# A change to a kernel

A Trainium2 kernel in raw Bass. Each change is traced through the code before it is run; then its result is given, and at the end why.

## The inputs

From the reference program:

~~~python
kernel_name = 'mk_decoder_postln_d1_seqx_r4_be45d5'
~~~

The reference program's inputs, by name, type and shape:

~~~text
x: float32 [16, 256, 256]
ctx_1024: float32 [16, 256, 256]
mask_BxS2_bk0: bool [16, 256]
L0_attn_W_in: float32 [2064, 256]
L0_attn_b_in: float32 [2064]
L0_attn_in_ln_w: float32 [256]
L0_attn_in_ln_b: float32 [256]
L0_attn_W_out: float32 [256, 512]
L0_attn_out_ln_w: float32 [256]
L0_attn_out_ln_b: float32 [256]
L0_attn_smear_factor: float32 [16]
L0_attn_log_scale: float32 [16]
L0_xattn_g1: float32 [256]
L0_xattn_b1: float32 [256]
L0_xattn_g2: float32 [256]
L0_xattn_b2: float32 [256]
L0_xattn_Wq: float32 [256, 1024]
L0_xattn_Wkv: float32 [256, 2048]
L0_xattn_Wout: float32 [1024, 256]
L0_ffn_Wr: float32 [256, 8]
L0_ffn_br: float32 [8]
L0_ffn_W1: float32 [8, 256, 1024]
L0_ffn_b1: float32 [8, 1024]
L0_ffn_W2: float32 [8, 1024, 256]
L0_ffn_b2: float32 [8, 256]
~~~

## The kernel

This version passes the check below. Parts that the changes do not touch are left out, as marked.

~~~python
from contextlib import ExitStack
import numpy as np
import concourse.bass as bass
from concourse import mybir
F32 = mybir.dt.float32
F32R = mybir.dt.float32r
U8 = mybir.dt.uint8
I32 = mybir.dt.int32
U32 = mybir.dt.uint32
ALU = mybir.AluOpType
ACT = mybir.ActivationFunctionType
AX_X = mybir.AxisListType.X
P = 128
B, S, D = 16, 256, 256
TC = S // P
KC = D // P
EPS = 1e-5
HEADS = 16
DH_A = 32
D_EXP = HEADS * DH_A
EC = D_EXP // P
HPC = P // DH_A
# ... lines 23 to 25 left out
INNER = HEADS * DH_X
XC = INNER // P
N_KEYS = 2 * S
NC = N_KEYS // P
PX_RING = 8
X_SCALE = 1.0 / float(np.sqrt(DH_X))
MASKED = -1.0e30
E, F, TOP = 8, 1024, 2
T = B * S
# ... lines 35 to 48 left out
class Signal:
    def __init__(self, sem, per, start=None):
        self.sem, self.per = sem, per
        self.start = per if start is None else start
    def at(self, b, n):
# ... lines 54 to 60 stand in the diff
    with stack:
        def sem(name):
            return stack.enter_context(nc.semaphore(name))
        def sig(name, per, start=None):
            return Signal(sem(name), per, start)
        def keep(name, shape, dt=F32):
            return stack.enter_context(nc.sbuf_tensor(name, shape, dt))
        passed = {e: sem(f"passed_{e}") for e in ("pool", "dve", "sp")}
        ident = keep("ident", [P, P])
        gates = keep("gates", [P, B + 1, TC, TOP])
        counts = keep("counts", [P, E])
        with ExitStack() as inner:
            def half(name, shape):
                return inner.enter_context(nc.sbuf_tensor(name, shape, F32))
            vx = half("x_vx", [P, NC, INNER])
            pt = half("x_pt", [P, PX_RING, N_KEYS])
            wkv_s = vx[:].rearrange("p (k h) n -> p k (h n)", k=KC)
            wq_s = pt[:, 0:KC * INNER // N_KEYS, :].rearrange("p (k h) n -> p k (h n)", k=KC)
            wox = half("wox", [P, XC, D])
            wr_s = half("wr_s", [P, KC, E])
            col = half("col", [P, 28])
# ... lines 82 to 96 stand in the diff
        def bank(name):
            return stack.enter_context(nc.psum_tensor(name, [P, 512], F32))
        win_s = wkv_s
        win_hi = sb("win_hi", [P, KC, 4 * D_EXP], F32R)
        win_lo = sb("win_lo", [P, KC, 4 * D_EXP], F32R)
# ... lines 102 to 106 left out
        onw, onb = row[:, 0:256], row[:, 256:512]
# ... lines 108 to 110 left out
        q_scale = sb("q_scale", [P, EC])
        q_bias = sb("q_bias", [P, EC])
# ... lines 113 to 118 left out
        x_raw = sb("x_raw", [P, TC, D])
        zx = sb("zx", [P, TC, D])
        xn_t = sb("xn_t", [P, KC, S])
        xn_hi = sb("xn_hi", [P, KC, S], F32R)
        xn_lo = sb("xn_lo", [P, KC, S], F32R)
# ... lines 124 to 131 left out
        q_hi = sb("q_hi", [P, EC, S], F32R)
        q_lo = sb("q_lo", [P, EC, S], F32R)
        k_hi = sb("k_hi", [P, EC, S], F32R)
        k_lo = sb("k_lo", [P, EC, S], F32R)
# ... lines 136 to 141 stand in the diff
        prob = sb("prob", [P, PROB_RING, 3 * P])
        low = sb("low", [P, HEADS, TC])
        den = sb("den", [P, HEADS, TC])
        rden = sb("rden", [P, EC, TC])
        rden_wide = sb("rden_wide", [P, TC, EC, DH_A])
        scaled_silu = sb("scaled_silu", [P, S])
# ... lines 148 to 156 stand in the diff
        mv = sb("mv", [P, len(LNS), TC, 2])
        var_eps = sb("var_eps", [P, len(LNS), TC])
        rstd = sb("rstd", [P, len(LNS), TC])
        proj = [bank(f"proj{i}") for i in range(2)]
        score = [bank(f"score{i}") for i in range(2)]
        ptb = [bank(f"ptb{i}") for i in range(2)]
        av = [bank(f"av{i}") for i in range(2)]
# ... lines 164 to 172 stand in the diff
            apart_ = [sig(f"{name}{n}", max(k for k, g in zip(NTH, (0, 1, 1)) if g == n)) for n in range(2)]
# ... lines 174 to 180 stand in the diff
        pos_steps, p_half_ready = sig("pos_steps", 4), sig("p_half_ready", 2)
        q_split, k_split = sig("q_split", 2), sig("k_split", 2)
        out_used = sig("out_used", 1)
        silu_ready = sig("silu_ready", 1, 0)
        score_filled, score_taken = sig("score_filled", HEADS), sig("score_taken", HEADS)
# ... lines 186 to 191 stand in the diff
        N_CONSTS, N_VCONSTS, N_IN, N_LATE = 10, 8 + KC, 16 * (9 + 2 * EC), 16 * 4
        xn_hi_ready, xn_split = sig("xn_hi_ready", 1), sig("xn_split", 1)
        def gate_columns(w, k):
# ... lines 195 to 200 stand in the diff
            def rows_of(nb):
                return x[nb].rearrange("(c p) d -> p c d", p=P)
            def pass_wait(s, value):
                sp.wait_ge(s.sem, value)
                sp.sem_inc(passed["sp"], 1)
            def spread_to(parts, g, sources):
# ... lines 207 to 230 stand in the diff
            w_in_rows = w_in_t.rearrange("(k p) n -> p k n", p=P)
            sp.dma_start(win_s, w_in_rows[:, :, 0:4 * D_EXP]).then_inc(in_weights, 16)
            sp.dma_start(win_y[:], w_in_rows[:, :, 4 * D_EXP:W_COLS]).then_inc(in_weights, 16)
            sp.dma_start(x_again[:], rows_of(0)).then_inc(again_loaded.sem, 16)
            sp.wait_ge(consts, N_CONSTS)
            sp.dma_start(list_dram[0:JUNK, :].rearrange("(p n) a -> p (n a)", p=P), no_token[:].rearrange("p n a -> p (n a)")).then_inc(list_zeroed, 16)
# ... lines 237 to 244 stand in the diff
            sp.dma_start(wr_s[:], wr.rearrange("(k p) n -> p k n", p=P)).then_inc(late_weights, 16)
# ... lines 246 to 259 stand in the diff
            sp.wait_ge(x_loaded.sem, x_loaded.at(B, 16))
            for g in range(HPC):
                sp.wait_ge(parts_loaded[g].sem, parts_loaded[g].at(B - 1, parts_loaded[g].per))
        @block.gpsimd
        def _(pool):
            pool.memset(ident[:], 0.0).then_inc(consts, 1)
# ... lines 266 to 281 left out
            def reciprocal_root(b, ln):
                pool.wait_ge(stats_ready[ln].sem, stats_ready[ln].at(b, NTH[ln]))
                pool.sem_inc(passed["pool"], 1)
                pool.tensor_scalar(var_eps[:, ln, :], mv[:, ln, :, 1], EPS, None, ALU.add).then_inc(var_ready[ln].sem, 1)
                pool.wait_ge(var_ready[ln].sem, var_ready[ln].at(b, NTH[ln]))
                pool.tensor_tensor(rstd[:, ln, :], var_eps[:, ln, :], minus_half[:], ALU.pow).then_inc(rstd_ready[ln].sem, 1)
            def low_q(b):
                for n in range(2):
                    m = slice(2 * n, 2 * n + 2)
                    f = QP + n
                    pool.wait_ge(proj_taken[f % 2].sem, proj_taken[f % 2].at(b, f // 2 + 1))
                    pool.tensor_tensor(q_lo[:, m, :], q_t[:, m, :], q_hi[:, m, :].bitcast(F32), ALU.subtract).then_inc(q_split.sem, 1)
            def low_k(b):
                for n in range(2):
                    m = slice(2 * n, 2 * n + 2)
                    pool.wait_ge(k_hi_ready.sem, k_hi_ready.at(b, n + 1))
# ... lines 298 to 324 stand in the diff
            for hh in range(HPC):
                act.dma_start(smls[DH_A * hh:DH_A * (hh + 1), :],
                              heads_rows[hh:hh + 1, 0:2 * EC].broadcast_to([DH_A, 2 * EC])).then_inc(in_weights, 16)
# ... lines 328 to 338 left out
            def taken(ins, f):
                ins.then_inc(proj_taken[f % 2].sem, 1)
            def filled(b, f):
                act.wait_ge(proj_filled.sem, proj_filled.at(b, f + 1))
            def exps(b, u):
# ... lines 344 to 349 left out
            def take_transposed(b, u):
                act.wait_ge(pt_filled.sem, pt_filled.at(b, u + 1))
                act.wait_ge(av_done.sem, av_done.at(b, u // EC - 1))
                nc.scalar.copy(pt[:, u % PT_RING, :], ptb[u % 2][:, 0:3 * P]).then_inc(pt_taken[u % 2].sem, 1)
            def take_xt(b):
                filled(b, XT)
                for k in range(KC):
                    ins = nc.scalar.activation(xn_t[:, k, :], proj[XT % 2][:, k * S:(k + 1) * S], ACT.Identity,
                                               bias=inb[:, k:k + 1], scale=inw[:, k:k + 1])
                taken(ins, XT)
                act.wait_ge(proj_taken[XT % 2].sem, proj_taken[XT % 2].at(b, XT // 2 + 1))
                nc.scalar.copy(xn_hi[:], xn_t[:]).then_inc(xn_hi_ready.sem, 1)
# ... lines 362 to 380 stand in the diff
                for i in range(2):
                    m = 2 * n + i
                    ins = nc.scalar.activation(k_prev[:, m, 1:S + 1], proj[f % 2][:, i * S:(i + 1) * S], ACT.Identity,
                                               bias=bk[:, m:m + 1], scale=smear[:, m:m + 1])
# ... lines 385 to 390 stand in the diff
                f = PP + n
                act.wait_ge(p_half_ready.sem, p_half_ready.at(b, n + 1))
                act.wait_ge(silu_ready.sem, silu_ready.at(b, 1))
                for i in range(2):
                    m = 2 * n + i
                    ins = nc.scalar.activation(p_tanh[:, m, :], proj[f % 2][:, i * S:(i + 1) * S], ACT.Tanh,
                                               bias=half_bp[:, m:m + 1], scale=0.5)
                taken(ins, f)
            def take_output(c):
                def part(b):
                    filled(b, WO + c)
                    act.wait_ge(out_used.sem, out_used.at(b - 1, 1))
                    taken(nc.scalar.copy(out_s[:, c, :], proj[(WO + c) % 2][:, 0:D]), WO + c)
                return part
            def projections(b):
# ... lines 406 to 432 stand in the diff
        def _(dve):
            def apart(signal, value):
                dve.wait_ge(signal.sem, value)
                dve.sem_inc(passed["dve"], 1)
            def filled(b, f):
                dve.wait_ge(proj_filled.sem, proj_filled.at(b, f + 1))
            def taken(ins, f):
# ... lines 440 to 445 stand in the diff
                ins = dve.tensor_copy(q_parts[3 * DH_A:P, g, :, :],
                                      own_rows[3 * DH_A:P, g, :].unsqueeze(2).broadcast_to([P - 3 * DH_A, EC, S]))
# ... lines 448 to 450 left out
            dve.tensor_scalar(unsmear[:], smear[:], -0.5, 0.5, ALU.mult, ALU.add).then_inc(consts_v, 1)
            dve.tensor_scalar(q_scale[:], q_scale[:], 1.0 / float(np.sqrt(DH_A)), None, ALU.mult).then_inc(consts_v, 1)
# ... lines 453 to 458 left out
            dve.tensor_scalar(half_by[:], by[:], 0.5, None, ALU.mult).then_inc(consts_v, 1)
            dve.wait_ge(consts_v, 6)
            dve.tensor_scalar(smear[:], smear[:], 0.5, 0.5, ALU.mult, ALU.add)
            dve.tensor_tensor(q_bias[:], bq, q_scale[:], ALU.mult)
            dve.tensor_tensor(k_prev[:, :, 0], unsmear[:], bk, ALU.mult).then_inc(consts_v, 1)
            for k in range(KC):
                dve.wait_ge(consts_a, 2 + k + 1)
# ... lines 466 to 480 stand in the diff
                ins.then_inc(half_stats[ln].sem, 1)
                apart(half_stats[ln], half_stats[ln].at(b, NTH[ln]))
                for c in range(TC):
                    ins = dve.bn_aggr(mv[:, ln, c, :], stat[:, ln, c, :])
                ins.then_inc(stats_ready[ln].sem, 1)
            def normalise(ln, out, src, c):
                return dve.tensor_scalar(out, src, mv[:, ln, c, 0:1], rstd[:, ln, c:c + 1], ALU.subtract, ALU.mult)
# ... lines 488 to 506 stand in the diff
                dve.tensor_copy(pos_parts[0:HEADS, :], pos[:]).then_inc(pos_steps.sem, 1)
                dve.wait_ge(pos_steps.sem, pos_steps.at(b, 3))
                dve.tensor_tensor(pos_parts[32:32 + HEADS, :], pos[:], pos_parts[0:HEADS, :].bitcast(F32),
                                  ALU.subtract).then_inc(pos_steps.sem, 1)
            def take_k(b, n):
# ... lines 512 to 521 left out
            def half_p(b, n):
# ... lines 523 to 529 left out
            def gate(b, g):
                if g == 0:
                    filled(b, WO + 1)
                dve.wait_ge(gated.sem, gated.at(b, g))
                dve.wait_ge(av_done.sem, av_done.at(b, g + 1))
# ... lines 535 to 547 stand in the diff
                dve.wait_ge(proj_taken[f % 2].sem, proj_taken[f % 2].at(b - 1, f // 2 + 1))
                dve.scalar_tensor_tensor(out=silu_p, in0=p_tanh[:], scalar=1.0, in1=p_half[:],
                                         op0=ALU.add, op1=ALU.mult).then_inc(silu_ready.sem, 1)
            def masked_scores(b, u):
                apart(pt_filled, pt_filled.at(b, u - PROB_RING + 1))
# ... lines 553 to 558 left out
            def one_over_sums(b, g):
                dve.wait_ge(exp_ready.sem, exp_ready.at(b, EC * (g + 1)))
                dve.reciprocal(rden[:], den[:, EC * g:EC * (g + 1), :]).then_inc(rden_known.sem, 1)
            def widen(b, g):
                dve.wait_ge(rden_known.sem, rden_known.at(b, g + 1))
                dve.wait_ge(av_done.sem, av_done.at(b, g))
                dve.tensor_copy(rden_wide[:], rden[:].rearrange("p m c -> p c m").unsqueeze(3).broadcast_to([P, TC, EC, DH_A])).then_inc(rden_ready.sem, 1)
            def out_stats(b):
# ... lines 567 to 629 stand in the diff
                pe.wait_ge(proj_taken[f % 2].sem, proj_taken[f % 2].at(b, f // 2))
                return proj[f % 2]
            def in_sbuf(b, f):
                pe.wait_ge(proj_taken[f % 2].sem, proj_taken[f % 2].at(b, f // 2 + 1))
# ... lines 634 to 645 left out
            def x_transposed(b):
                bk_ = free(b, XT)
                pe.wait_ge(zx_ready.sem, zx_ready.at(b, 1))
                for k in range(KC):
                    for c in range(TC):
                        ins = transpose(bk_[:, k * S + c * P:k * S + (c + 1) * P], zx[:, c, k * P:(k + 1) * P], ident[:])
                full(ins)
            def project_y(b):
                bk_ = free(b, YP)
                in_sbuf(b, XT)
# ... lines 656 to 662 stand in the diff
                if i == 1:
                    full(ins)
            def chunks_of(f0, col0):
                return [lambda b, m=m: chunk(b, f0 + m // 2, m % 2, col0 + m * P) for m in range(EC)]
# ... lines 667 to 670 left out
            def scores(b, u):
# ... lines 672 to 678 left out
                ins.then_inc(score_filled.sem, 1)
            def transposes(b, u):
                pe.wait_ge(pt_taken[u % 2].sem, pt_taken[u % 2].at(b, u // 2))
                pe.wait_ge(exp_ready.sem, exp_ready.at(b, u + 1))
                for i in range(3):
                    ins = transpose(ptb[u % 2][:, i * P:(i + 1) * P], prob[:, u % PROB_RING, i * P:(i + 1) * P], ident[:])
# ... lines 685 to 692 stand in the diff
                    transpose(av[g % 2][:, S + c * P:S + (c + 1) * P], rden_wide[:, c, :, :].rearrange("p m d -> p (m d)"), ident[:])
                for k in range(2):
                    pe.wait_ge(pt_taken[k].sem, pt_taken[k].at(b, 2 * g + 2))
# ... lines 696 to 702 left out
            def output(c):
                def part(b):
                    pe.wait_ge(gated.sem, gated.at(b - 1, HPC))
                    bk_ = free(b, WO + c)
                    full(project(bk_[:, 0:D], lambda k: gated_t[:, k, c * P:(c + 1) * P], lambda k: wo[:, k, :], EC))
                return part
            for g in range(HPC):
                ins = matmul(av[g // 2][:, (g % 2) * S:(g % 2 + 1) * S], ident[:], causal[:], start=True, stop=True)
            ins.then_inc(av_done.sem, 1)
            for m in range(EC):
# ... lines 713 to 750 stand in the diff
                part(B)
def cross_phase(nc, sem, passed, sig, ctx_in, mask, x1_dram, x2_dram, list_dram, ident, vx, pt, wq_s, wkv_s, wox, wr_s, col, row,
                gates, counts):
    FILLS = 26
# ... lines 755 to 759 left out
    LNS = LN_LAT, LN_CTX, LN_X2 = range(3)
    UNITS = 2 * HEADS
    PROB_RING = 6
    QUADS = HEADS // 4
    with ExitStack() as stack:
        def sb(name, shape, dt=F32):
            return stack.enter_context(nc.sbuf_tensor("x_" + name, shape, dt))
        def bank(name):
            return stack.enter_context(nc.psum_tensor("x_" + name, [P, 512], F32))
        def signal(name, per, start=None):
# ... lines 770 to 772 left out
        before = sb("before", [P, P])
# ... lines 774 to 792 left out
        q_hi = sb("q_hi", [P, XC, S], F32R)
        q_lo = sb("q_lo", [P, XC, S], F32R)
        whole = sb("whole", [P, WHOLES, 2 * S])
        k_hi = sb("k_hi", [P, XC, N_KEYS], F32R)
        k_lo = sb("k_lo", [P, XC, N_KEYS], F32R)
        prob = sb("prob", [P, PROB_RING, N_KEYS])
        low = sb("low", [P, UNITS])
        den = sb("den", [P, UNITS])
# ... lines 801 to 806 left out
        mv = sb("mv", [P, len(LNS), TC, 2])
        var_eps = sb("var_eps", [P, len(LNS), TC])
        rstd = sb("rstd", [P, len(LNS), TC])
# ... lines 810 to 829 left out
        proj = [bank(f"proj{i}") for i in range(2)]
# ... lines 831 to 835 left out
        again_loaded, x2_stored = signal("again_loaded", 16, 0), signal("x2_stored", 16)
        scattered, scatter_over = signal("scattered", 16 * TC * TOP, 0), signal("scatter_over", 1)
        mask_ready = signal("mask_ready", 1)
        residual_ready = signal("residual_ready", 1)
        NTH = (1, 2, 1)
# ... lines 841 to 843 left out
        half_stats, stats_ready, var_ready, rstd_ready = (
            norm_signals(name) for name in ("half_stats", "stats_ready", "var_ready", "rstd_ready"))
        zlat_ready, zctx_ready, x2_ready = signal("zlat_ready", 1), signal("zctx_ready", 1), signal("x2_ready", 1)
        proj_filled = signal("proj_filled", FILLS)
        proj_taken = [signal(f"proj_taken{i}", FILLS // 2) for i in range(2)]
# ... lines 849 to 851 left out
        score_filled, score_taken = signal("score_filled", UNITS), signal("score_taken", UNITS)
        exp_ready, prob_ready = signal("exp_ready", UNITS), signal("prob_ready", HEADS)
        rden_ready = signal("rden_ready", HEADS)
        pt_filled = signal("pt_filled", UNITS)
        pt_taken = [signal(f"pt_taken{i}", HEADS) for i in range(2)]
        av_done = signal("av_done", XC)
# ... lines 858 to 875 left out
            def pass_wait(s, value):
                sp.wait_ge(s.sem, value)
                sp.sem_inc(passed["sp"], 1)
# ... lines 879 to 994 left out
            def taken(ins, f):
                ins.then_inc(proj_taken[f % 2].sem, 1)
            def filled(b, f):
                act.wait_ge(proj_filled.sem, proj_filled.at(b, f + 1))
            def exps(b, u):
                act.wait_ge(score_taken.sem, score_taken.at(b, u + 1))
                slot = prob[:, u % PROB_RING, :]
                nc.scalar.activation(slot, slot, ACT.Exp, bias=low[:, u:u + 1], scale=-1.0,
                                     accum_out=den[:, u:u + 1]).then_inc(exp_ready.sem, 1)
            def take_transposed(b, u):
                act.wait_ge(pt_filled.sem, pt_filled.at(b, u + 1))
                act.wait_ge(av_done.sem, av_done.at(b, u // 4 - 1))
                nc.scalar.copy(pt[:, u % PX_RING, :], ptb[u % 2][:, :]).then_inc(pt_taken[u % 2].sem, 1)
# ... lines 1008 to 1037 left out
            def take_v(b, f, n, half):
                filled(b, f)
                last = (b, XC // 2) if half == 0 else (b - 1, XC)
                act.wait_ge(av_done.sem, av_done.at(*last))
                taken(nc.scalar.copy(vx[:, n, 512 * half:512 * (half + 1)], proj[f % 2][:, :]), f)
            def part(n):
                return lambda b: high_part(b, n)
# ... lines 1045 to 1083 left out
            def filled(b, f):
                dve.wait_ge(proj_filled.sem, proj_filled.at(b, f + 1))
            def taken(ins, f):
                ins.then_inc(proj_taken[f % 2].sem, 1)
# ... lines 1088 to 1107 left out
            def normalise(ln, out, src, c):
                return dve.tensor_scalar(out, src, mv[:, ln, c, 0:1], rstd[:, ln, c:c + 1], ALU.subtract, ALU.mult)
# ... lines 1110 to 1142 left out
            def take_v(b, f, n, half):
                filled(b, f)
                last = (b, XC // 2) if half == 0 else (b - 1, XC)
                dve.wait_ge(av_done.sem, av_done.at(*last))
                taken(dve.tensor_copy(vx[:, n, 512 * half:512 * (half + 1)], proj[f % 2][:, :]), f)
# ... lines 1148 to 1214 left out
            def part(n):
                return lambda b: take_part(b, n)
# ... lines 1217 to 1261 left out
            def in_sbuf(b, f):
                pe.wait_ge(proj_taken[f % 2].sem, proj_taken[f % 2].at(b, f // 2 + 1))
# ... lines 1264 to 1426 left out
        def sb(name, shape, dt=F32):
            return stack.enter_context(nc.sbuf_tensor(name, shape, dt))
        def bank(name):
            return stack.enter_context(nc.psum_tensor(name, [P, 512], F32))
        def sig(name, per, start=None):
            return Signal(sem(name), per, RING * per if start is None else start)
# ... lines 1433 to 1517 left out
            def pass_wait(s, value):
                if not (isinstance(value, int) and value <= 0):
                    sp.wait_ge(s.sem, value)
                    sp.sem_inc(passed["sp"], 1)
# ... lines 1522 to 1877 left out
    smear, scale = a("L0_attn_smear_factor"), a("L0_attn_log_scale")
# ... lines 1879 to 1909 left out
~~~

## The check

Each version is built for the chip and then run in the instruction-level simulator with its race detector on. The run must end, and the outputs must be finite and agree with the reference within bounds. A version can fail by a data race, a semaphore race, a deadlock, NaN or inf, wrong values, a read of memory that it has not written, or a refusal by the build. The simulator fills memory that was never written with NaN and refuses most reads of bytes that still belong to an earlier tile. The race detector takes semaphore waits and drains, with what follows from them, as order. Queue order serves between TensorE's matmuls and transposes, except in the row-tile case below; on another engine it does not order a compute instruction's write after an earlier compute instruction's read, whatever the distance. It also counts as data races, when nothing orders them, two engines on one PSUM bank and 32-partition quadrant, reads included; two matmuls from different row tiles of one tiling mode into one bank and quadrant; and two Pool instructions in which different Q7 cores both read or both write the same 16 partitions, the cores being counted from each operand's start partition. A wait on an engine's compute instruction covers its earlier compute instructions. Most reads of SBUF or PSUM bytes last written under another tensor's name are refused, padding included.

## Change 1, to the kernel above

~~~diff
--- before.py
+++ after.py
@@ -54,7 +54,7 @@
         return b * self.per + (self.start + n)
 def decoder_layer(nc, x, ctx_in, mask, w_in_t, w_out_t, wq, wkv, wout, cols, rows, heads_rows, y_bias, wr,
                   w1, b1, w2, b2, out):
-    x1_dram = nc.dram_tensor("x1_rows", (T + S, D), F32).ap()
+    x1_dram = nc.dram_tensor("x1_rows", (T + 2 * S, D), F32).ap()
     x2_dram = nc.dram_tensor("x2_rows", (T + S, D), F32).ap()
     list_dram = nc.dram_tensor("expert_list", (LIST, ENTRY), I32).ap()
     stack = ExitStack()
@@ -82,15 +82,16 @@
             row = half("row", [P, 2 * D + E])
             self_phase(nc, sem, passed, sig, x, w_in_t, w_out_t, wq, wkv, wout, wr, cols, rows, heads_rows, y_bias, x1_dram,
                        list_dram, ident, wq_s, wkv_s, wox, wr_s, col, row, pt[:, KC * INNER // N_KEYS:, :])
-            cross_phase(nc, sem, passed, sig, ctx_in, mask, x1_dram, x2_dram, list_dram, ident, vx, pt, wq_s, wkv_s, wox, wr_s, col,
+            cross_phase(nc, sem, passed, sig, ctx_in, mask, x1_dram[S:T + 2 * S, :], x2_dram, list_dram, ident, vx, pt, wq_s, wkv_s, wox, wr_s, col,
                         row, gates, counts)
         expert_phase(nc, sem, passed, w1, b1, w2, b2, x2_dram, list_dram, out, ident, gates, counts)
 def self_phase(nc, sem, passed, sig, x, w_in_t, w_out_t, wq, wkv, wout, wr, cols, rows, heads_rows, y_bias, x1_dram, list_dram,
                ident, wq_s, wkv_s, wox, wr_s, col, row, spare):
     FILLS = 12
-    XT, YP, QP, WO, KP, PP, VP = 0, 1, 2, 4, 6, 8, 10
+    XT, YP, KP, QP, WO, PP, VP = 0, 1, 2, 4, 6, 8, 10
     LNS = LN_X, LN_OUT, LN_RES = range(3)
-    PROB_RING, PT_RING = 6, 2 * EC
+    PROB_RING, PT_RING = 4, 2 * EC
+    LAG = 3
     with ExitStack() as stack:
         def sb(name, shape, dt=F32):
             return stack.enter_context(nc.sbuf_tensor(name, shape, dt))
@@ -136,6 +137,7 @@
         q_parts = sb("q_parts", [P, HPC, EC, S], F32R)
         k_parts = sb("k_parts", [P, HPC, EC, S], F32R)
         v_a = sb("v_a", [P, TC, D_EXP])
+        v_next = sb("v_next", [P, TC, D_EXP])
         p_tanh = sb("p_tanh", [P, EC, S])
         p_half = sb("p_half", [P, EC, S])
         silu_p, gated_t = (spare[:, 2 * n:2 * n + 2, :].rearrange("p (m h) (i s) -> p (m h i) s", h=2, i=2) for n in range(2))
@@ -148,9 +150,7 @@
         bv_row = sb("bv_row", [P, D_EXP])
         pt = sb("pt", [P, PT_RING, 3 * P])
         x_again = sb("x_again", [P, TC, D])
-        x_res = sb("x_res", [P, TC, D])
         out_s = sb("out_s", [P, TC, D])
-        centred = sb("centred", [P, TC, D])
         res1 = sb("res1", [P, TC, D])
         x1 = sb("x1", [P, TC, D])
         stat = sb("stat", [P, len(LNS), TC, 6])
@@ -164,9 +164,9 @@
         in_weights, late_weights = sem("in_weights"), sem("late_weights")
         consts, consts_v, consts_a = sem("consts"), sem("consts_v"), sem("consts_a")
         list_zeroed, bias_spread = sem("list_zeroed"), sem("bias_spread")
-        x_loaded, again_loaded = sig("x_loaded", 16), sig("again_loaded", 16, 0)
+        x_loaded, again_loaded = sig("x_loaded", 16), sig("again_loaded", 16)
         parts_loaded = [sig(f"parts_loaded{g}", 16 * 8) for g in range(HPC)]
-        x1_stored = sig("x1_stored", 16)
+        x1_stored = sig("x1_stored", 16, 32)
         residual_ready = sig("residual_ready", 1)
         NTH = (1, 1, 2)
         def norm_signals(name):
@@ -174,7 +174,7 @@
             return [apart_[g] for g in (0, 1, 1)]
         half_stats, stats_ready, var_ready, rstd_ready = (
             norm_signals(name) for name in ("half_stats", "stats_ready", "var_ready", "rstd_ready"))
-        zx_ready, x_res_ready, x1_ready = sig("zx_ready", 1), sig("x_res_ready", 1), sig("x1_ready", 1)
+        zx_ready, x_res_ready, x1_ready = sig("zx_ready", 1), sig("x_res_ready", 1), sig("x1_ready", 1, 2)
         proj_filled = sig("proj_filled", FILLS)
         proj_taken = [sig(f"proj_taken{i}", FILLS // 2) for i in range(2)]
         k_prev_ready, k_hi_ready = sig("k_prev_ready", 2), sig("k_hi_ready", 2)
@@ -186,6 +186,7 @@
         exp_ready, rden_ready = sig("exp_ready", HEADS), sig("rden_ready", HPC)
         rden_known = sig("rden_known", HPC)
         gate_scaled = sig("gate_scaled", HPC)
+        v_ready = sig("v_ready", TC)
         pt_filled = sig("pt_filled", HEADS)
         pt_taken = [sig(f"pt_taken{i}", HEADS // 2) for i in range(2)]
         av_done, gated = sig("av_done", HPC), sig("gated", HPC)
@@ -195,6 +196,8 @@
             return w[:, k, 3 * D_EXP:4 * D_EXP].rearrange("p (g m d) -> p g m d", g=HPC, m=EC)
         def gate_columns_of(w, k):
             return w[:, k, 3 * D_EXP:4 * D_EXP].rearrange("p (m g d) -> p g m d", g=HPC, m=EC)
+        def unit(b, n):
+            return (b, n) if n >= 0 else (b - 1, n + HEADS)
         block = stack.enter_context(nc.Block())
         @block.sync
         def _(sp):
@@ -207,24 +210,25 @@
                 for place, src in enumerate(sources):
                     sp.dma_start(parts[DH_A * place:DH_A * (place + 1), g, :, :].bitcast(F32),
                                  src[DH_A * g:DH_A * (g + 1), :, :].bitcast(F32)).then_inc(parts_loaded[g].sem, 16)
-            def spread_q_and_pos(b, g):
+            def spread(b, g):
+                if g == 0:
+                    sp.wait_ge(pos_steps.sem, pos_steps.at(b, 4))
                 sp.wait_ge(score_filled.sem, score_filled.at(b, EC * g + EC))
-                spread_to(q_parts, g, (q_hi, q_lo, q_hi))
                 for n in range(2):
                     sp.dma_start(k_parts[3 * DH_A + n * HEADS:3 * DH_A + (n + 1) * HEADS, g, :, :].bitcast(F32),
                                  pos_parts[32 * n:32 * n + HEADS, :].bitcast(F32).unsqueeze(1).broadcast_to([HEADS, EC, S])).then_inc(parts_loaded[g].sem, 16)
-            def spread_early(b):
-                sp.wait_ge(q_split.sem, q_split.at(b, 2))
-                sp.wait_ge(pos_steps.sem, pos_steps.at(b, 4))
-                for g in range(HPC - 1):
-                    spread_q_and_pos(b, g)
-                sp.wait_ge(k_split.sem, k_split.at(b, 2))
-                for g in range(HPC - 1):
-                    spread_to(k_parts, g, (k_hi, k_hi, k_lo))
-            def spread_last(b):
-                g = HPC - 1
-                spread_q_and_pos(b, g)
+                if g == 0:
+                    sp.wait_ge(k_split.sem, k_split.at(b, 2))
                 spread_to(k_parts, g, (k_hi, k_hi, k_lo))
+                if g == 0:
+                    sp.wait_ge(q_split.sem, q_split.at(b, 2))
+                spread_to(q_parts, g, (q_hi, q_lo, q_hi))
+            def store_x1(b):
+                pass_wait(x1_ready, x1_ready.at(b, 1))
+                sp.dma_start(x1_dram.rearrange("(b c p) d -> b p c d", c=TC, p=P)[b + 1], x1[:]).then_inc(x1_stored.sem, 16)
+            def load_again(b, batch):
+                pass_wait(residual_ready, residual_ready.at(b - 1, 1))
+                sp.dma_start(x_again[:], rows_of(batch)).then_inc(again_loaded.sem, 16)
             sp.dma_start(x_raw[:], rows_of(0)).then_inc(x_loaded.sem, 16)
             sp.dma_start(col[:], cols).then_inc(in_weights, 16)
             sp.dma_start(row[:], rows.broadcast_to([P, rows.shape[1]])).then_inc(in_weights, 16)
@@ -237,8 +241,8 @@
             sp.wait_ge(zx_ready.sem, zx_ready.at(-1, 1))
             sp.dma_start(x_raw[:], rows_of(1)).then_inc(x_loaded.sem, 16)
             sp.wait_ge(consts_v, N_VCONSTS)
-            spread_early(-1)
-            spread_last(-1)
+            for g in range(HPC):
+                spread(-1, g)
             sp.dma_start(wkv_s, wkv.rearrange("(k p) n -> p k n", p=P)).then_inc(late_weights, 16)
             sp.dma_start(wq_s, wq.rearrange("(k p) n -> p k n", p=P)).then_inc(late_weights, 16)
             sp.dma_start(wox[:], wout.rearrange("(m p) n -> p m n", p=P)).then_inc(late_weights, 16)
@@ -246,14 +250,14 @@
             with sp.Fori(0, B) as b:
                 pass_wait(zx_ready, zx_ready.at(b, 1))
                 sp.dma_start(x_raw[:], rows_of((b + 2) % B)).then_inc(x_loaded.sem, 16)
-                pass_wait(x_res_ready, x_res_ready.at(b, 1))
-                sp.dma_start(x_again[:], rows_of(b)).then_inc(again_loaded.sem, 16)
-                spread_early(b)
-                pass_wait(x1_ready, x1_ready.at(b, 1))
-                sp.dma_start(x1_dram.rearrange("(b c p) d -> b p c d", c=TC, p=P)[b], x1[:]).then_inc(x1_stored.sem, 16)
-                spread_last(b)
-            sp.wait_ge(x1_ready.sem, x1_ready.at(B, 1))
-            sp.dma_start(x1_dram.rearrange("(b c p) d -> b p c d", c=TC, p=P)[B], x1[:]).then_inc(x1_stored.sem, 16)
+                for g in range(HPC - 1):
+                    spread(b, g)
+                load_again(b, (b + B - 1) % B)
+                store_x1(b - 1)
+                spread(b, HPC - 1)
+            load_again(B, B - 1)
+            for b in (B - 1, B):
+                store_x1(b)
             sp.wait_ge(x1_stored.sem, x1_stored.at(B, 16))
             sp.wait_ge(list_zeroed, 16)
             sp.wait_ge(late_weights, N_LATE)
@@ -298,27 +302,50 @@
                     pool.tensor_tensor(k_lo[:, m, :], k_t[:, m, :], k_hi[:, m, :].bitcast(F32), ALU.subtract).then_inc(k_split.sem, 1)
             def residual(b):
                 pool.wait_ge(again_loaded.sem, again_loaded.at(b, 16))
-                pool.wait_ge(residual_ready.sem, residual_ready.at(b - 1, 1))
-                pool.tensor_tensor(x_res[:], x_again[:], onb.unsqueeze(1).broadcast_to([P, TC, D]), ALU.add).then_inc(x_res_ready.sem, 1)
-            pool.sem_inc(x_res_ready.sem, 1)
-            for s in (var_ready, rstd_ready):
-                for ln in (LN_OUT, LN_RES):
-                    pool.sem_inc(s[ln].sem, 1)
-            reciprocal_root(-1, LN_X)
+                pool.tensor_tensor(x_again[:], x_again[:], onb.unsqueeze(1).broadcast_to([P, TC, D]), ALU.add).then_inc(x_res_ready.sem, 1)
+            def low_x(b):
+                pool.wait_ge(xn_hi_ready.sem, xn_hi_ready.at(b, 1))
+                pool.tensor_tensor(xn_lo[:], xn_t[:], xn_hi[:].bitcast(F32), ALU.subtract).then_inc(xn_split.sem, 1)
+            def values_in_place(b):
+                pool.wait_ge(av_done.sem, av_done.at(b - 1, HPC))
+                for f in (VP, VP + 1):
+                    pool.wait_ge(proj_taken[f % 2].sem, proj_taken[f % 2].at(b - 1, f // 2 + 1))
+                    pool.sem_inc(passed["pool"], 1)
+                    pool.tensor_copy(v_a[:, f - VP, :], v_next[:, f - VP, :]).then_inc(v_ready.sem, 1)
+            def normalise(ln, out, src, ready, b):
+                pool.wait_ge(rstd_ready[ln].sem, rstd_ready[ln].at(b, NTH[ln]))
+                pool.sem_inc(passed["pool"], 1)
+                for c in range(TC):
+                    ins = pool.tensor_scalar(out[:, c, :], src[:, c, :], mv[:, ln, c, 0:1], rstd[:, ln, c:c + 1], ALU.subtract, ALU.mult)
+                ins.then_inc(ready.sem, 1)
+            def x_normalised(b):
+                reciprocal_root(b, LN_X)
+                normalise(LN_X, zx, x_raw, zx_ready, b)
+            def x1_of(b):
+                reciprocal_root(b, LN_RES)
+                pool.wait_ge(x1_stored.sem, x1_stored.at(b, 0))
+                normalise(LN_RES, x1, res1, x1_ready, b)
+            pool.sem_inc(x1_ready.sem, 1)
+            pool.sem_inc(v_ready.sem, TC)
+            x_normalised(-1)
             pool.wait_ge(in_weights, N_IN)
+            low_x(-1)
+            low_k(-1)
             low_q(-1)
-            low_k(-1)
-            reciprocal_root(0, LN_X)
+            x_normalised(0)
             with pool.Fori(0, B) as b:
+                low_x(b)
+                reciprocal_root(b - 1, LN_OUT)
+                values_in_place(b)
+                residual(b - 1)
+                low_k(b)
+                low_q(b)
+                x_normalised(b + 1)
+                x1_of(b - 1)
+            for b in (B - 1, B):
+                reciprocal_root(b, LN_OUT)
                 residual(b)
-                low_q(b)
-                for ln in (LN_OUT, LN_RES):
-                    reciprocal_root(b, ln)
-                low_k(b)
-                reciprocal_root(b + 1, LN_X)
-            residual(B)
-            for ln in (LN_OUT, LN_RES):
-                reciprocal_root(B, ln)
+                x1_of(b)
         @block.scalar
         def _(act):
             act.dma_start(by[:], y_bias).then_inc(in_weights, 16)
@@ -362,19 +389,17 @@
             def take_y(b):
                 filled(b, YP)
                 taken(nc.scalar.activation(gate_tanh[:], proj[YP % 2][0:HEADS, 0:S], ACT.Tanh, bias=half_by[:, 0:1], scale=0.5), YP)
-            def take_q(b, n):
+            def take_q(b, n, i):
                 f = QP + n
-                if n == 0:
+                if n == 0 and i == 0:
                     act.wait_ge(q_split.sem, q_split.at(b - 1, 2))
-                    for g in range(HPC):
-                        act.wait_ge(parts_loaded[g].sem, parts_loaded[g].at(b - 1, parts_loaded[g].per))
                 filled(b, f)
+                m = 2 * n + i
                 for dst in (q_t, q_hi):
-                    for i in range(2):
-                        m = 2 * n + i
-                        ins = nc.scalar.activation(dst[:, m, :], proj[f % 2][:, i * S:(i + 1) * S], ACT.Identity,
-                                                   bias=q_bias[:, m:m + 1], scale=q_scale[:, m:m + 1])
-                taken(ins, f)
+                    ins = nc.scalar.activation(dst[:, m, :], proj[f % 2][:, i * S:(i + 1) * S], ACT.Identity,
+                                               bias=q_bias[:, m:m + 1], scale=q_scale[:, m:m + 1])
+                if i == 1:
+                    taken(ins, f)
             def smear_k(b, n):
                 f = KP + n
                 filled(b, f)
@@ -385,6 +410,9 @@
                 ins.then_inc(k_prev_ready.sem, 1)
             def high_k(b, n):
                 f = KP + n
+                if n == 0:
+                    for g in range(HPC):
+                        act.wait_ge(parts_loaded[g].sem, parts_loaded[g].at(b - 1, parts_loaded[g].per))
                 act.wait_ge(proj_taken[f % 2].sem, proj_taken[f % 2].at(b, f // 2 + 1))
                 nc.scalar.copy(k_hi[:, 2 * n:2 * n + 2, :], k_t[:, 2 * n:2 * n + 2, :]).then_inc(k_hi_ready.sem, 1)
             def tanh_p(b, n):
@@ -406,27 +434,30 @@
                 take_xt(b)
                 take_y(b)
                 for n in range(2):
-                    take_q(b, n)
-                for n in range(2):
                     smear_k(b, n)
                     high_k(b, n)
                 for n in range(2):
+                    for i in range(2):
+                        take_q(b, n, i)
+                for n in range(2):
                     tanh_p(b, n)
-            for s in (exp_ready, *pt_taken):
-                act.sem_inc(s.sem, s.per)
+            act.sem_inc(exp_ready.sem, HEADS)
+            for s in pt_taken:
+                act.sem_inc(s.sem, (HEADS - LAG) // 2)
+            act.sem_inc(pt_taken[0].sem, 1)
             projections(-1)
-            steps = {1: [take_xt], 2: [take_y], 3: [lambda b: take_q(b, 0)], 4: [lambda b: take_q(b, 1)],
-                     5: [take_output(0)], 6: [take_output(1)], 7: [lambda b: smear_k(b, 0)], 9: [lambda b: smear_k(b, 1), lambda b: high_k(b, 0)],
-                     11: [lambda b: high_k(b, 1)], 12: [lambda b: tanh_p(b, 0)],
+            steps = {1: [take_xt], 3: [take_y], 4: [lambda b: smear_k(b, 0)], 5: [lambda b: smear_k(b, 1)], 6: [lambda b: high_k(b, 0)],
+                     7: [lambda b: high_k(b, 1), lambda b: take_q(b, 0, 0)], 8: [lambda b: take_q(b, 0, 1)], 9: [lambda b: take_q(b, 1, 0)],
+                     10: [lambda b: take_q(b, 1, 1), take_output(0)], 11: [take_output(1)], 13: [lambda b: tanh_p(b, 0)],
                      14: [lambda b: tanh_p(b, 1)]}
             with act.Fori(0, B) as b:
-                for i in range(HEADS + 3):
-                    if i < HEADS:
-                        exps(b, i)
-                    if i >= 3:
-                        take_transposed(b, i - 3)
+                for i in range(HEADS):
+                    exps(b, i)
+                    take_transposed(*unit(b, i - LAG))
                     for part in steps.get(i, ()):
                         part(b)
+            for i in range(LAG):
+                take_transposed(*unit(B, i - LAG))
             for c in range(TC):
                 take_output(c)(B)
         @block.vector
@@ -440,6 +471,9 @@
                 ins.then_inc(proj_taken[f % 2].sem, 1)
             dve.memset(silu_p, 0.0)
             dve.memset(gated_t, 0.0)
+            for part in (prob, pt, v_a, out_s):
+                dve.memset(part[:], 0.0)
+            dve.memset(den[:], 1.0)
             dve.memset(one_keep[:], 1.0).then_inc(consts_v, 1)
             dve.wait_ge(consts, N_CONSTS)
             for g in range(HPC):
@@ -466,15 +500,12 @@
                 dve.tensor_tensor(win_lo[:, k, 0:3 * D_EXP], win_s[:, k, 0:3 * D_EXP], win_hi[:, k, 0:3 * D_EXP].bitcast(F32), ALU.subtract)
                 dve.tensor_tensor(gate_columns(win_lo, k), gate_columns_of(win_s, k), gate_columns(win_hi, k).bitcast(F32),
                                   ALU.subtract).then_inc(consts_v, 1)
-            for s in (half_stats, stats_ready):
-                for ln in (LN_OUT, LN_RES):
-                    dve.sem_inc(s[ln].sem, 1)
-            for s in (residual_ready, x1_ready, x1_stored, out_used, score_taken):
+            for s in (residual_ready, x1_stored, score_taken):
                 dve.sem_inc(s.sem, s.per)
             for s in (rden_known, rden_ready):
-                dve.sem_inc(s.sem, HPC)
+                dve.sem_inc(s.sem, HPC - 1)
             for s in (gate_scaled, gated):
-                dve.sem_inc(s.sem, HPC - 1)
+                dve.sem_inc(s.sem, HPC - 2)
             def stats(b, ln, sources):
                 for c in range(TC):
                     ins = dve.bn_stats(stat[:, ln, c, :], sources[c])
@@ -488,19 +519,12 @@
             def x_stats(b):
                 dve.wait_ge(x_loaded.sem, x_loaded.at(b, 16))
                 stats(b, LN_X, [x_raw[:, c, :] for c in range(TC)])
-            def x_normalised(b):
-                dve.wait_ge(rstd_ready[LN_X].sem, rstd_ready[LN_X].at(b, NTH[LN_X]))
-                for c in range(TC):
-                    ins = normalise(LN_X, zx[:, c, :], x_raw[:, c, :], c)
-                ins.then_inc(zx_ready.sem, 1)
-            def low_x(b):
-                dve.wait_ge(xn_hi_ready.sem, xn_hi_ready.at(b, 1))
-                dve.tensor_tensor(xn_lo[:], xn_t[:], xn_hi[:].bitcast(F32), ALU.subtract).then_inc(xn_split.sem, 1)
             def forget_gates(b):
                 dve.wait_ge(proj_taken[YP % 2].sem, proj_taken[YP % 2].at(b, YP // 2 + 1))
                 dve.tensor_scalar(gate_sig[:], gate_tanh[:], 0.5, 0.5, ALU.mult, ALU.add).then_inc(pos_steps.sem, 1)
                 dve.wait_ge(pos_steps.sem, pos_steps.at(b, 1))
                 dve.tensor_tensor_scan(pos[:], one_keep[:], gate_sig[:], 0.0, ALU.mult, ALU.add).then_inc(pos_steps.sem, 1)
+            def place_pos(b):
                 dve.wait_ge(pos_steps.sem, pos_steps.at(b, 2))
                 for g in range(HPC):
                     dve.wait_ge(parts_loaded[g].sem, parts_loaded[g].at(b - 1, parts_loaded[g].per))
@@ -535,13 +559,11 @@
                 dve.tensor_tensor(scaled_silu[:], av[g % 2][:, S:2 * S], silu_p[:, g, :], ALU.mult).then_inc(gate_scaled.sem, 1)
                 dve.wait_ge(gate_scaled.sem, gate_scaled.at(b, g + 1))
                 dve.tensor_tensor(gated_t[:, g, :], av[g % 2][:, 0:S], scaled_silu[:], ALU.mult).then_inc(gated.sem, 1)
-            def last_gate(b):
-                gate(b - 1, HPC - 1)
-            def take_v(b):
-                dve.wait_ge(av_done.sem, av_done.at(b - 1, HPC))
-                for f in (VP, VP + 1):
-                    filled(b - 1, f)
-                    taken(dve.tensor_tensor(v_a[:, f - VP, :], proj[f % 2][:, :], bv_row[:], ALU.add), f)
+            def take_v(b, c):
+                f = VP + c
+                filled(b, f)
+                dve.wait_ge(v_ready.sem, v_ready.at(b, c + 1))
+                taken(dve.tensor_tensor(v_next[:, c, :], proj[f % 2][:, :], bv_row[:], ALU.add), f)
             def silu(b):
                 dve.wait_ge(gated.sem, gated.at(b - 1, HPC))
                 f = PP + 1
@@ -567,63 +589,67 @@
                 f = WO + 1
                 dve.wait_ge(proj_taken[f % 2].sem, proj_taken[f % 2].at(b, f // 2 + 1))
                 stats(b, LN_OUT, [out_s[:, c, :] for c in range(TC)])
-            def residual_sum(b):
+            def centred(b):
+                dve.wait_ge(x1_ready.sem, x1_ready.at(b - 1, 1))
                 dve.wait_ge(rstd_ready[LN_OUT].sem, rstd_ready[LN_OUT].at(b, NTH[LN_OUT]))
                 for c in range(TC):
-                    ins = dve.scalar_tensor_tensor(out=centred[:, c, :], in0=out_s[:, c, :],
+                    ins = dve.scalar_tensor_tensor(out=res1[:, c, :], in0=out_s[:, c, :],
                                                    scalar=mv[:, LN_OUT, c, 0:1], in1=onw,
                                                    op0=ALU.subtract, op1=ALU.mult)
                 ins.then_inc(out_used.sem, 1)
+            def residual_sum(b):
                 dve.wait_ge(x_res_ready.sem, x_res_ready.at(b, 1))
                 dve.wait_ge(out_used.sem, out_used.at(b, 1))
                 for c in range(TC):
-                    ins = dve.scalar_tensor_tensor(out=res1[:, c, :], in0=centred[:, c, :], scalar=rstd[:, LN_OUT, c:c + 1],
-                                                   in1=x_res[:, c, :], op0=ALU.mult, op1=ALU.add)
+                    ins = dve.scalar_tensor_tensor(out=res1[:, c, :], in0=res1[:, c, :], scalar=rstd[:, LN_OUT, c:c + 1],
+                                                   in1=x_again[:, c, :], op0=ALU.mult, op1=ALU.add)
                 ins.then_inc(residual_ready.sem, 1)
             def residual_stats(b):
                 dve.wait_ge(residual_ready.sem, residual_ready.at(b, 1))
                 stats(b, LN_RES, [res1[:, c, :] for c in range(TC)])
-            def x1_of(b):
-                dve.wait_ge(x1_stored.sem, x1_stored.at(b, 0))
-                dve.wait_ge(rstd_ready[LN_RES].sem, rstd_ready[LN_RES].at(b, NTH[LN_RES]))
-                for c in range(TC):
-                    ins = normalise(LN_RES, x1[:, c, :], res1[:, c, :], c)
-                ins.then_inc(x1_ready.sem, 1)
             dve.wait_ge(bias_spread, EC)
             dve.tensor_copy(bv_row[:], proj[0][:, :]).then_inc(consts_v, 1)
             x_stats(-1)
-            x_normalised(-1)
-            low_x(-1)
             forget_gates(-1)
+            place_pos(-1)
             for n in range(2):
                 take_k(-1, n)
             for n in range(2):
                 half_p(-1, n)
             x_stats(0)
-            x_normalised(0)
-            steps = {0: [take_v], 1: [last_gate], 2: [low_x, silu], 3: [forget_gates], 7: [out_stats], 8: [residual_sum, lambda b: take_k(b, 0)], 9: [residual_stats, lambda b: gate(b, 0)],
-                     10: [lambda b: take_k(b, 1)], 11: [lambda b: half_p(b, 0)], 12: [x1_of], 13: [lambda b: half_p(b, 1), lambda b: gate(b, 1)],
-                     14: [lambda b: x_stats(b + 1)], 16: [lambda b: x_normalised(b + 1)], 17: [lambda b: gate(b, 2)]}
+            steps = {0: [lambda b: one_over_sums(b - 1, 3), lambda b: take_v(b - 1, 0)],
+                     1: [lambda b: widen(b - 1, 3), lambda b: gate(b - 1, 2)],
+                     2: [lambda b: take_v(b - 1, 1)],
+                     3: [lambda b: out_stats(b - 1)],
+                     4: [lambda b: one_over_sums(b, 0), forget_gates],
+                     5: [lambda b: widen(b, 0), lambda b: gate(b - 1, 3)],
+                     6: [lambda b: take_k(b, 0), lambda b: centred(b - 1)],
+                     7: [lambda b: take_k(b, 1)],
+                     8: [lambda b: one_over_sums(b, 1), silu],
+                     9: [lambda b: widen(b, 1), place_pos],
+                     10: [lambda b: x_stats(b + 1)],
+                     11: [lambda b: residual_sum(b - 1)],
+                     12: [lambda b: one_over_sums(b, 2), lambda b: residual_stats(b - 1)],
+                     13: [lambda b: widen(b, 2), lambda b: half_p(b, 0)],
+                     14: [lambda b: half_p(b, 1), lambda b: gate(b, 0)],
+                     15: [lambda b: gate(b, 1)]}
             with dve.Fori(0, B) as b:
-                for i in range(HEADS + 2):
-                    if i < HEADS:
-                        masked_scores(b, i)
-                    if i >= EC and i % EC == 0:
-                        one_over_sums(b, i // EC - 1)
-                    if i >= EC and i % EC == 1:
-                        widen(b, i // EC - 1)
-                    for part in steps.get(i, ()):
+                for i in range(HEADS):
+                    masked_scores(b, i)
+                    for part in steps[i]:
                         part(b)
-            take_v(B)
-            last_gate(B)
-            for part in (out_stats, residual_sum, residual_stats, x1_of):
-                part(B)
+            for i in (0, 1, 2, 5):
+                for part in (steps[i] if i != 5 else steps[i][1:]):
+                    part(B)
+            for b in (B - 1, B):
+                for part in (out_stats, centred, residual_sum, residual_stats):
+                    part(b)
         @block.tensor
         def _(pe):
             pe.wait_ge(consts, N_CONSTS)
             pe.wait_ge(in_weights, N_IN)
-            for s, n in ((score_filled, HEADS), (pt_filled, HEADS),
-                         (av_done, HPC - 1)):
+            for s, n in ((score_filled, HEADS), (pt_filled, HEADS - LAG),
+                         (av_done, HPC - 2)):
                 pe.sem_inc(s.sem, n)
             matmul, transpose = nc.tensor.matmul, nc.tensor.transpose
             def free(b, f):
@@ -656,7 +682,7 @@
                 full(project(bk_[0:HEADS, 0:S], lambda k: win_y[:, k, :], lambda k: xn_t[:, k, :], KC))
             def chunk(b, f, i, col0):
                 bk_ = free(b, f) if i == 0 else proj[f % 2]
-                if f == QP and i == 0:
+                if f == KP and i == 0:
                     pe.wait_ge(xn_split.sem, xn_split.at(b, 1))
                 ins = project_parts(bk_[:, i * S:(i + 1) * S], lambda a, k: win_parts[a][:, k, col0:col0 + P],
                                     lambda a, k: xn_parts[a][:, k, :])
@@ -685,8 +711,7 @@
                 ins.then_inc(pt_filled.sem, 1)
             def values(b, g):
                 if g == 0:
-                    in_sbuf(b - 1, VP)
-                    in_sbuf(b - 1, VP + 1)
+                    pe.wait_ge(v_ready.sem, v_ready.at(b, TC))
                 pe.wait_ge(gated.sem, gated.at(b, g - 1))
                 pe.wait_ge(rden_ready.sem, rden_ready.at(b, g + 1))
                 for c in range(TC):
@@ -713,38 +738,44 @@
                 transpose(proj[0][:, m * P:(m + 1) * P], bv[:, m:m + 1].broadcast_to([P, P]), ident[:]).then_inc(bias_spread, 1)
             pe.wait_ge(consts_v, N_VCONSTS)
             outputs = [output(c) for c in range(TC)]
-            inputs = [x_transposed, project_y, *chunks_of(QP, 0), *chunks_of(KP, D_EXP), *chunks_of(PP, 3 * D_EXP),
+            inputs = [x_transposed, project_y, *chunks_of(KP, D_EXP), *chunks_of(QP, 0), *chunks_of(PP, 3 * D_EXP),
                       lambda b: project_v(b, 0), lambda b: project_v(b, 1)]
             def skip(b, f):
                 free(b, f)
                 in_sbuf(b, f - 1) if f > 0 else in_sbuf(b - 1, FILLS - 1)
                 pe.sem_inc(proj_taken[f % 2].sem, 1)
                 pe.sem_inc(proj_filled.sem, 1)
-            n_first = 2 + EC
+            n_first = 2 + 2 * EC
             for part in inputs[:n_first]:
                 part(-1)
             for c in range(TC):
                 skip(-1, WO + c)
             for part in inputs[n_first:]:
                 part(-1)
-            before_ = {2: inputs[1], 3: inputs[3], 4: inputs[5]}
-            before_.update({6 + n: part for n, part in enumerate(inputs[n_first:])})
-            after_ = {0: inputs[0], 2: inputs[2], 3: inputs[4], 4: outputs[0], 5: outputs[1]}
+            k_chunks, q_chunks, p_chunks = (inputs[2 + n * EC:2 + (n + 1) * EC] for n in range(3))
+            v_parts = inputs[2 + 3 * EC:]
+            before_ = {3: k_chunks[0], 4: k_chunks[1], 5: k_chunks[3], 6: q_chunks[1], 7: q_chunks[3], 10: outputs[1], 12: p_chunks[1],
+                       13: p_chunks[3]}
+            after_ = {0: inputs[0], 2: inputs[1], 4: k_chunks[2], 5: q_chunks[0], 6: q_chunks[2], 8: outputs[0], 11: p_chunks[0],
+                      12: p_chunks[2], 14: v_parts[0], 15: v_parts[1]}
+            def group_over(b, i):
+                g = (i - EC - LAG) // EC
+                if (i - EC - LAG) % EC == 0:
+                    values(*((b, g) if g >= 0 else (b - 1, g + HPC)))
             scores(0, 0)
             with pe.Fori(0, B) as b:
-                for i in range(HEADS + 4):
+                for i in range(HEADS):
                     if i in before_:
                         before_[i](b)
-                    if 3 <= i < HEADS + 3:
-                        transposes(b, i - 3)
-                    if i + 1 < HEADS:
-                        scores(b, i + 1)
-                    elif i == HEADS + 2:
-                        scores(b + 1, 0)
-                    if i >= EC + 3 and (i - EC - 3) % EC == 0:
-                        values(b, (i - EC - 3) // EC)
+                    transposes(*unit(b, i - LAG))
+                    scores(*((b, i + 1) if i + 1 < HEADS else (b + 1, 0)))
+                    group_over(b, i)
                     if i in after_:
                         after_[i](b)
+            for i in range(LAG + 1):
+                if i < LAG:
+                    transposes(*unit(B, i - LAG))
+                group_over(B, i)
             for f in range(WO):
                 skip(B, f)
             for part in outputs:
~~~

### Trace

1. Hunks in order.
 - x1_dram grows by S rows; cross_phase gets the slice from row S on.
 - Fill indices become KP=2, QP=4, WO=6; PROB_RING drops to 4, LAG=3.
 - v_next is added; x_res and centred go.
 - again_loaded start 16, x1_stored start 32, x1_ready start 2; v_ready and unit() are new.
 - SP: spread, store_x1, load_again; the x1 store is one iteration later and x_again is reloaded by load_again.
 - Pool: takes normalise, low_x, values_in_place, x1_of; residual adds in place into x_again.
 - ACT: take_q is split, high_k takes the parts_loaded waits, pt_taken starts at 7 and 6.
 - DVE: memsets of prob, pt, v_a, out_s, den; initial increments changed; take_v writes v_next; centred writes res1; new step table.
 - PE: initial increments, new order, group_over, new tail.

2. Prob ring. masked_scores(0,0) waits pt_filled.at(0,-3) = 16-3 = 13. PE increments by HEADS-LAG = 13, so it passes. transposes(-1,13) waits pt_taken[1].at(-1,6) = 6 and starts at 6; unit 14 waits pt_taken[0].at(-1,7) = 7, which starts at 7. Unit 15 waits for 7 on bank 1, given by take_transposed(-1,13). Slots 1, 2, 3 are zeroed by the memset, which precedes the consts_v increment PE waits on through N_VCONSTS. At i=4, masked_scores waits for unit 0's transpose, issued at PE i=3. The ring closes in steady state too.

3. Groups. (i-7)%4==0 gives i=3: values(b-1,3), 7: g=0, 11: g=1, 15: g=2. values(-1,3) needs pt_taken.at(-1,8) = 8 on both banks: units 14 and 15, transposed at i=1 and 2. av_done starts at 2 plus one from the causal matmul, 3, and becomes 4. gate(-1,2) needs av_done 3, gated 2 and gate_scaled 3: initial 2 plus its own. These agree.

4. v_a. values_in_place(0) waits av_done 4 and both take_v(-1) fills, then takes v_ready from 2 to 4; values(0,0) waits v_ready.at(0,2) = 4. take_v(-1,c) waits 1 and 2, met by the initial TC. The next take_v waits the copy out of v_next. No cycle: Pool reaches it after reciprocal_root(-1,LN_OUT), which needs DVE's step 3 only.

5. Projection banks. After step 0, XT on bank 0 needs 6 takes, the last being take_v(-1,0) at DVE step 0. YP on bank 1 follows take_v(-1,1) at step 2. K chunks 0 and 1 fill bank 0, then 2 and 3 bank 1; ACT smears at steps 4 and 5, in order. Outputs come at fills 6 and 7, PE steps 8 and 10, and ACT takes them at 10 and 11. gate(b,0) at step 14 waits WO+1. No reversed fill is found.

6. Which first trip do the delayed residual parts make? With b=0, DVE calls out_stats(-1), centred(-1), residual_sum(-1), residual_stats(-1). Their signals must hold no count from before. stats_ready, half_stats and out_used lost their initial increments: `out_used.at(-1,1)` = 1 is given by centred(-1). x1_ready has start 2 and an initial 1: x1_of(-1) makes 2 = at(-1,1). x1_stored has start 32 and initial 16: at(-1,0) = 16, and store_x1(-1) gives 32 = at(0,0). These are coherent.

7. residual_ready is the one left over. `sig("residual_ready", 1)` has start 1, so at(b,1) = b+2 and at(-1,1) = 1. The DVE line `for s in (residual_ready, x1_stored, score_taken): dve.sem_inc(s.sem, s.per)` makes it 1 beforehand. residual_sum(-1) then takes it to 2. So does residual_stats(-1) really wait for the sum? Its wait is for 1, already true. At trip b the value before residual_sum(b-1) is 1+b, and at(b-1,1) = b+1: always one early. At the tail, residual_stats(B) waits 18, while 1+17 = 18 stands before residual_sum(B).

8. Does another wait order residual_sum(b-1) before residual_stats(b-1)? The sum is in step 11 after masked_scores(b,11). Step 12 has masked_scores(b,12) waiting pt_filled.at(b,9), then one_over_sums(b,2) waiting exp_ready.at(b,12). The latter follows score_taken of unit 11, which is before the sum. Neither covers it. The bn_stats thus reads res1 with no order after its writer; the Trainium skill, on VectorE, says the DRAIN does not make a same-engine read-after-write safe.

9. The same count guards x_again. load_again(b) does `pass_wait(residual_ready, residual_ready.at(b - 1, 1))`, then a DMA into x_again[:]. For b=0 it waits 1, true from the start. What precedes it on SP is spread(0,0..2): pos_steps from DVE step 9, score_filled.at(0,12), k_split and q_split. Pool's residual(-1) precedes low_k(0), so Pool's in-place add is ordered. DVE's residual_sum(-1) reads x_again at step 11. The score fill of unit 11 is issued at PE step 10 and needs only earlier DVE takes. Thus nothing orders that read before the DMA's write. It is a second race on every trip, and could bring the next batch's rows in without the onb bias.

10. Remaining places. x_res_ready: residual(-1) gives 1 = at(-1,1). again_loaded: the first load gives 16 = at(-1,16), and load_again(0) gives 32 = at(0,16). x1 store rows: b+1 from 0 to 17 over T+2S rows, 18 batches of S; the slice from S drops store 0. The store at b+1 = 1 is attention of batch -1, as in the old scheme's row 0. Pool's operands are all in SBUF, so PSUM does not bar the moved work there. SBUF change: v_next adds 4 KiB, prob loses 3 KiB, x_res and centred lose 4 KiB; it shrinks.

11. Weighing. No cycle shows up; an early-by-one count makes waits looser, not stuck. The missing order between residual_sum and residual_stats on res1 is certain on every schedule at trip 0, and the unguarded x_again reload stands beside it. Wrong values are possible but the detector should report first. The forecast is a data race.

Verdict before the run: it fails with a data race (chance of passing: 4 in 100).

### Result

The version deadlocked.

~~~text
DeadlockException: Deadlock detected!
simulate(): machine quiescent with 22 timeline(s) still parked — deadlock:
  Core 0: PE waits for ACT, ACT waits for PE.
  The program has branches, so an instruction said to be still to come may never run.
  Core 0: PE is stuck at I-1593 (Matmult, kernel.py:664): proj_taken1 (Sem131) is 8 and must be >= 9. ACT I-532 (Activation, kernel.py:391) adds 1 on each pass of its loop, and ACT is stuck in that loop at I-631; 10 more instructions would add to it.
  Core 0: ACT is stuck at I-631 (EventSemaphore, just before kernel.py:380): pt_filled (Sem147) is 23 and must be >= 24. PE I-1343 (Matmult, kernel.py:710) adds 1 on each pass of its loop, and PE is stuck in that loop at I-1593; 18 more instructions would add to it.
  Core 0: DVE is stuck at I-1046 (EventSemaphore, just before kernel.py:577): pt_filled (Sem147) is 23 and must be >= 24. PE I-1343 (Matmult, kernel.py:710) adds 1 on each pass of its loop, and PE is stuck in that loop at I-15
~~~

## Trying a fix

PE waits for `proj_taken1` 9 = at(0,3), the `free` of fill 7, `outputs[1]`; 8 counts six from trip -1, `YP` and `KP + 1`. The ninth is `take_q(b, 1, 1)` in ACT's step 10, behind `take_transposed(0, 7)`. That wants `pt_filled` 24 and sees 23: unit 7 is transposed in PE's step 10, behind `10: outputs[1]` in `before_`. DVE's 24 is `masked_scores(0, 11)`; its text is cut. So the new `before_` entry closes a cycle that step 5 missed. The output must follow that transpose and still precede ACT's step 11: `after_[10]` does. The other printed fills follow their takes. Steps 7 and 9 stand too: `residual_ready` starts one high, so that initial increment goes.

~~~diff
--- before.py
+++ after.py
@@ -501,5 +501,5 @@
                 dve.tensor_tensor(gate_columns(win_lo, k), gate_columns_of(win_s, k), gate_columns(win_hi, k).bitcast(F32),
                                   ALU.subtract).then_inc(consts_v, 1)
-            for s in (residual_ready, x1_stored, score_taken):
+            for s in (x1_stored, score_taken):
                 dve.sem_inc(s.sem, s.per)
             for s in (rden_known, rden_ready):
@@ -755,7 +755,7 @@
             k_chunks, q_chunks, p_chunks = (inputs[2 + n * EC:2 + (n + 1) * EC] for n in range(3))
             v_parts = inputs[2 + 3 * EC:]
-            before_ = {3: k_chunks[0], 4: k_chunks[1], 5: k_chunks[3], 6: q_chunks[1], 7: q_chunks[3], 10: outputs[1], 12: p_chunks[1],
+            before_ = {3: k_chunks[0], 4: k_chunks[1], 5: k_chunks[3], 6: q_chunks[1], 7: q_chunks[3], 12: p_chunks[1],
                        13: p_chunks[3]}
-            after_ = {0: inputs[0], 2: inputs[1], 4: k_chunks[2], 5: q_chunks[0], 6: q_chunks[2], 8: outputs[0], 11: p_chunks[0],
+            after_ = {0: inputs[0], 2: inputs[1], 4: k_chunks[2], 5: q_chunks[0], 6: q_chunks[2], 8: outputs[0], 10: outputs[1], 11: p_chunks[0],
                       12: p_chunks[2], 14: v_parts[0], 15: v_parts[1]}
             def group_over(b, i):
~~~

In `after_[10]` the output follows unit 7's transpose, so ACT can reach its last `take_q`; `take_output(1)` at step 11 and `p_chunks[2]` after step 12 still find their fill. With `residual_ready` from zero, `residual_sum(-1)` makes the 1 that `residual_stats(-1)` and `load_again(0)` want, and `residual_sum(15)` makes the 17 of the tail. Both waits come later now, but no cycle is found. SBUF is unchanged. Left-out lines keep a further race possible. Chance of passing: 82 in 100.

The patched version passed the check.

The run confirms that the program ends without a race and with right values; the patched version was not run on a chip. The patch cures both faults, and the projection now runs behind its step's transposes. One wording is too strong: the output need only precede the take inside ACT's step 11; `before_[11]` would also close no cycle. No run tested the `residual_ready` hunk alone, so its need rests on the recount.

## Why change 1 failed

Each engine issues in program order, and a wait blocks everything behind it, as the code shows. Before the change the outputs stood in `after_`, behind their step's transposes. A chip would hang too: the Trainium skill's page on debugging hangs names unsatisfiable semaphore waits. Second rule: an initial increment stands in for a producer that does not run; trip 0 now runs `residual_sum(-1)` itself, so `residual_ready` needs none.

The trace in hindsight. Step 5 went wrong. It wrote "Outputs come at fills 6 and 7, PE steps 8 and 10, and ACT takes them at 10 and 11" and "No reversed fill is found", checking the order of fills. Those step numbers are right, but it did not set the bank's previous take against the place inside the step. Step 11's "No cycle shows up" rests on that.

Steps 7 and 9 recount correctly: `residual_ready` is one early. Step 8 rests in part on left-out lines: `masked_scores(b, 12)` stands between the sum and its statistics, and a wait in its lines 553 to 558 on one of its own instructions would cover the sum. The race on `x_again` does not depend on those lines. The races that steps 8 and 9 name on `res1` and `x_again` showed in no run, since DVE stopped in step 11 before `residual_sum(-1)` and neither access pair was reached. The patched version drops the increment, so it does not have that fault. Step 11 ranked the race first without placing it after the step-10 cycle.

To carry over. When a schedule moves an instruction that waits, such as a PSUM fill, write the program order of every engine that its wait leads through, and check that the increment it waits for does not sit, directly or through other engines, behind a wait for a later instruction of the same engine.
